# A change to a kernel

A Trainium2 kernel in raw Bass. Each change is traced through the code before it is run; then its result is given, and at the end why.

## The inputs

From the reference program:

~~~python
kernel_name = 'mk_xattn_ffn_d1_seqx_r4_89e812'
~~~

The reference program's inputs, by name, type and shape:

~~~text
x: float32 [4, 512, 512]
ctx_512: float32 [4, 512, 128]
L0_xattn_Wq: float32 [128, 128]
L0_xattn_Wk: float32 [128, 128]
L0_xattn_gamma_raw: float32 []
L0_ffn_router_w: float32 [512, 32]
L0_ffn_router_bias: float32 [32]
L0_ffn_w_gate: float32 [32, 512, 256]
L0_ffn_w_up: float32 [32, 512, 256]
L0_ffn_w_down: float32 [32, 256, 512]
L0_ffn_sw_gate: float32 [512, 512]
L0_ffn_sw_up: float32 [512, 512]
L0_ffn_sw_down: float32 [512, 512]
~~~

## The kernel

This version passes the check below. Parts that the changes do not touch are left out, as marked.

~~~python
from contextlib import ExitStack
import numpy as np
import concourse.bass as bass
from concourse import mybir
F32 = mybir.dt.float32
F16 = mybir.dt.float16
ALU = mybir.AluOpType
I32 = mybir.dt.int32
ACT = mybir.ActivationFunctionType
AX = mybir.AxisListType
P = 128
HEADS = 4
TOP_K_RATIO = 0.3
EPS = 1e-5
GROUPS, TOP_GROUPS, TOP_EXPERTS = 8, 4, 8
ROUTED_SCALE = 2.5
NARROWINGS = 10
AT_ONCE = 5
BISECTIONS = 26
LOWEST = -3.0e38
W_SCALE = 256.0
class Chain:
    def __init__(self, engine, sem, base=0):
        self.engine, self.sem, self.base, self.n = engine, sem, base, 0
    def done(self, instruction):
        self.n += 1
        instruction.then_inc(self.sem, 1)
    def settle(self):
        self.engine.wait_ge(self.sem, self.base + self.n)
    def step(self, instruction):
        self.done(instruction)
        self.settle()
def xattn_moe_kernel(nc, x, ctx_in, Wq, Wk, gamma_raw, router_w, router_bias, w_gate, w_up, w_down,
                     sw_gate, sw_up, sw_down, out):
    B, N, H = x.shape
    D = ctx_in.shape[2]
    E, _, I = w_gate.shape
    SI = sw_gate.shape[1]
    RT = N // P
    KC = H // P
    IC = I // P
    TT = B * RT
    SH = SI // I
    EG = E // GROUPS
    KEEP = max(1, int(N * TOP_K_RATIO))
    LEAST = TT * TOP_EXPERTS
    PLAIN = LEAST + 2
    SKIP = 8
    NT = LEAST + E + 4
    XG = 4
    assert NARROWINGS % AT_ONCE == 0
    DVE_TILES = RT - 1
    WS = 4
    AHEAD = 2
    PIECES = 3
    QC = E * TT // P
    SIM_SCALE = 1.0 / (float(np.sqrt(np.float32(D // HEADS))) * HEADS)
    assert D == P and N == 512 and H == 512 and IC == 2
    with ExitStack() as stack:
        def sb(name, shape, dt=F32):
            return stack.enter_context(nc.sbuf_tensor(name, shape, dt))
        def sem(name):
            return stack.enter_context(nc.semaphore(name))
        bank = [stack.enter_context(nc.psum_tensor(f"bank{i}", [P, 512], F32)) for i in range(8)]
        xT16 = sb("xT16", [P, 2, KC, TT * P], F16)
        route = sb("route", [P, TT, E])
        acc = sb("acc", [P, TT, H])
        before = sb("before", [P, P])
        ones = sb("ones", [P, P])
# ... lines 70 to 84 left out
        xrows = nc.dram_tensor("xrows", [TT * P + P, H], F32).ap()
        table = nc.dram_tensor("table", [E * TT * P, 2], F32).ap()
        SEMS_B = ("cum_ready keys_ready records_ready scattered table_loaded counts_ready count_copied starts_ready "
                  "st_ready spread_ready onehot_ready ids_psum ids_copied tables_ready out_stored "
                  "first_loaded b_wload b_whi b_wlo gathered0 gathered1 gathered2 gathered3 xgT_ready xg_hi xg_lo "
                  "b_gu b_silu b_hid b_hidT b_hhi b_hlo b_down y_ready added_rows pchain echain")
        names = ("consts ident_zero small_loaded ctx_loaded x_loaded wT_ready wT_copied ctxT_ready hT_ready "
                 "qk_ready qk_copied sim_ready sim_copied sim16_ready dve_chain act_chain pool_chain gamma_ready var_ready sqrt_ready "
                 "coef_ready base_ready sig_ready adj_ready adjT_ready adjT_used mid_ready act_counted few_ready few_summed fallback0 fallback1 fallback2 fallback3 xn_ready xnT_ready xT32_ready "
                 "xhi_ready xlo_ready logits_ready scores_ready routed wload0 wload1 whi_ready wlo_ready gu_ready "
                 "silu_ready hid_ready hidT_ready hhi_ready hlo_ready down_ready added stored "
                 "rows_stored zeroed pool_consts "+SEMS_B).split()
        S = {n: sem(n) for n in names}
# ... lines 98 to 126 left out
        def convert_high(act, n):
            if isinstance(n, int) and n == 0:
                act.wait_ge(S["first_loaded"], 16 * PIECES)
            else:
                act.wait_ge(S["b_wload"], n * (16 * PIECES))
            for piece in range(2):
                nc.scalar.mul(gu_slot(n, 0, piece), stage_gu(n, piece), W_SCALE).then_inc(S["b_whi"], 1)
            nc.scalar.mul(dn_slot(n, 0), stage_dn(n), W_SCALE).then_inc(S["b_whi"], 1)
        def convert_low(dve, n):
            for piece in range(2):
                dve.wait_ge(S["b_whi"], PIECES * n + (piece + 1))
                nc.vector.scalar_tensor_tensor(gu_slot(n, 1, piece), stage_gu(n, piece), W_SCALE, gu_slot(n, 0, piece),
                                               ALU.mult, ALU.subtract).then_inc(S["b_wlo"], 16)
            dve.wait_ge(S["b_whi"], PIECES * n + PIECES)
            nc.vector.scalar_tensor_tensor(dn_slot(n, 1), stage_dn(n), W_SCALE, dn_slot(n, 0),
                                           ALU.mult, ALU.subtract).then_inc(S["b_wlo"], 16)
        phase = stack.enter_context(ExitStack())
        def sb(name, shape, dt=F32):
            return phase.enter_context(nc.sbuf_tensor(name, shape, dt))
# ... lines 146 to 153 left out
        ctx_sb = sb("ctx_sb", [P, RT, D])
        x_sb = sb("x_sb", [P, RT, H])
        base = sb("base", [P, RT, H])
        hT = sb("hT", [P, N])
        qT = sb("qT", [P, N])
        kT = sb("kT", [P, N])
        sim = sb("sim", [P, RT, N])
        sim16 = sb("sim16", [P, DVE_TILES, N], F16)
        moved = sb("moved", [P, RT])
        adj = sb("adj", [P, RT, N])
        under = tmp = sb("under", [P, RT, N])
        xT32 = under[:, :, :].rearrange("p i (k t) -> p i k t", k=KC)
        junk = sb("junk", [P, RT, N], mybir.dt.bfloat16)
        act_junk = sb("act_junk", [P, RT - DVE_TILES, N], mybir.dt.bfloat16)
        xn = sb("xn", [P, RT, H])
        st6 = sb("st6", [P, RT, 6])
        mv = sb("mv", [P, RT, 2])
        ve = sb("ve", [P, RT])
        sd = sb("sd", [P, RT])
        rs = sb("rs", [P, RT])
        nt = sb("nt", [P, RT])
        nt2 = sb("nt2", [P, RT])
        coefA = sb("coefA", [P, RT])
        coefB = sb("coefB", [P, RT])
        mx = sb("mx", [P, RT])
        rng = sb("rng", [P, RT])
        lo = sb("lo", [P, RT])
        mid = sb("mid", [P, RT])
        below = sb("below", [P, RT])
        cnt = sb("cnt", [P, RT])
        act_cnt = sb("act_cnt", [P, RT])
        dlt = sb("dlt", [P, RT])
        rank = sb("rank", [P, RT])
# ... lines 187 to 210 left out
        def _sl(b, i):
            return bass.ds(b * (RT * P) + i * P, P)
        def store_rows(sp, b):
            sp.wait_ge(S["xn_ready"], b + 1)
            sp.dma_start(xrows[b * N:(b + 1) * N, :].rearrange("(i p) h -> p i h", p=P), xn[:, :, :]).then_inc(S["rows_stored"], 16)
        with nc.Block() as block:
            @block.sync
            def _(sp):
                for i, w in enumerate((Wq, Wk)):
                    sp.dma_start(w_qk[:, i, :], w).then_inc(S["small_loaded"], 16)
                sp.dma_start(gcol[:, 0:1], gamma_raw.partition_broadcast(P)).then_inc(S["small_loaded"], 16)
                sp.dma_start(rw[:, :, :], router_w.rearrange("(k p) e -> p k e", p=P)).then_inc(S["small_loaded"], 16)
                sp.dma_start(bias[:, :], router_bias.partition_broadcast(P)).then_inc(S["small_loaded"], 16)
                sp.wait_ge(S["consts"], 3)
                sp.dma_start(xrows[TT * P:, :], zeros[:, :]).then_inc(S["rows_stored"], 16)
                sp.dma_start(out[TT * P:, :], zeros[:, :]).then_inc(S["zeroed"], 16)
                for c in range(2):
                    sp.dma_start(table.rearrange("(c p s) a -> c p (s a)", c=2, p=P)[c], zeros[:, 0:E * TT]).then_inc(S["zeroed"], 16)
                for b in range(B):
                    sp.wait_ge(S["ctxT_ready"], b)
                    sp.dma_start(ctx_sb[:, :, :], ctx_in.rearrange("b (i p) d -> b p i d", p=P)[bass.ds(b, 1)].rearrange("b p i d -> (b p) i d")).then_inc(S["ctx_loaded"], 16)
                    sp.wait_ge(S["base_ready"], b * RT)
                    sp.dma_start(x_sb[:, :, :], x.rearrange("b (i p) h -> b p i h", p=P)[bass.ds(b, 1)].rearrange("b p i h -> (b p) i h")).then_inc(S["x_loaded"], 16)
                    if b >= 1:
                        store_rows(sp, b - 1)
                load(sp, 0, 0, sw_gate[:, 0:I], sw_up[:, 0:I], sw_down[0:I, :])
                store_rows(sp, B - 1)
                sp.wait_ge(S["rows_stored"], 16 * (B + 1))
                sp.wait_ge(S["zeroed"], 48)
            @block.gpsimd
            def _(pool):
                nc.gpsimd.memset(ident[:, :], 0.0).then_inc(S["ident_zero"], 1)
                pool.wait_ge(S["ident_zero"], 1)
                nc.gpsimd.affine_select(out=ident[:, :], in_=ident[:, :], compare_op=ALU.not_equal, fill=1.0,
                                        base=0, pattern=[[-1, P]], channel_multiplier=1).then_inc(S["consts"], 1)
                nc.gpsimd.memset(zeros[:, :], 0.0).then_inc(S["consts"], 1)
                nc.gpsimd.memset(gs[:, :, GROUPS:], LOWEST).then_inc(S["consts"], 1)
                nc.gpsimd.memset(ones_col[:, :], 1.0).then_inc(S["consts"], 1)
                nc.gpsimd.iota(one_to_8i[:, :], [[1, 8]], base=1, channel_multiplier=0).then_inc(S["consts"], 1)
                ch = Chain(pool, S["echain"])
                ch.done(nc.gpsimd.memset(ones[:, :], 1.0))
                ch.done(nc.gpsimd.memset(before[:, :], 1.0))
                ch.done(nc.gpsimd.memset(expand[:, :], 1.0))
                ch.done(nc.gpsimd.iota(slot_base[:, :], [[TT * P, E]], base=1, channel_multiplier=0))
                ch.done(nc.gpsimd.iota(row_id[:, :], [[P, TT]], base=1, channel_multiplier=1))
                ch.done(nc.gpsimd.iota(trash[:, :], [[0, 1]], base=TT * P + 1, channel_multiplier=1))
                ch.done(nc.gpsimd.iota(tile_no[:, :], [[1, NT]], base=0, channel_multiplier=0))
                ch.done(nc.gpsimd.iota(j_of[:, :], [[0, 1]], base=0, channel_multiplier=1))
                ch.settle()
                ch.done(nc.gpsimd.affine_select(out=before[:, :], in_=before[:, :], compare_op=ALU.is_ge, fill=0.0, base=-1,
                                         pattern=[[1, P]], channel_multiplier=-1))
                ch.step(nc.gpsimd.affine_select(out=expand[:, :], in_=expand[:, :], compare_op=ALU.is_ge, fill=0.0, base=0,
                                         pattern=[[1, TT * E]], channel_multiplier=-TT))
                nc.gpsimd.affine_select(out=expand[:, :], in_=expand[:, :], compare_op=ALU.is_ge, fill=0.0, base=TT - 1,
                                 pattern=[[-1, TT * E]], channel_multiplier=TT).then_inc(S["pool_consts"], 1)
                for b in range(B):
                    pool.wait_ge(S["coef_ready"], b + 1)
                    pool.wait_ge(S["x_loaded"], b * 16 + 16)
                    pool.wait_ge(S["xn_ready"], b)
                    for i in range(RT):
                        nc.gpsimd.tensor_scalar(base[:, i, :], x_sb[:, i, :], coefA[:, i:i + 1], coefB[:, i:i + 1],
                                                ALU.mult, ALU.add).then_inc(S["base_ready"], 1)
            @block.tensor
            def _(pe):
                pe.wait_ge(S["consts"], 1)
                pe.wait_ge(S["small_loaded"], 5 * 16)
                for i in range(2):
                    nc.tensor.transpose(bank[1][:, i * D:(i + 1) * D], w_qk[:, i, :], ident[:, :]).then_inc(S["wT_ready"], 1)
                pe.wait_ge(S["wT_copied"], 1)
                def queries_keys(b):
                    pe.wait_ge(S["ctx_loaded"], b * 16 + 16)
                    for i in range(RT):
                        t = nc.tensor.transpose(bank[0][:, i * P:(i + 1) * P], ctx_sb[:, i, :], ident[:, :])
                    t.then_inc(S["ctxT_ready"], 1)
                    pe.wait_ge(S["hT_ready"], b + 1)
                    if b >= 2:
                        pe.wait_ge(S["xT32_ready"], RT * (b - 1))
                    for i in range(2):
                        nc.tensor.matmul(bank[1 + i][:, :], w_qkT[:, i, :], hT[:, :], start=True, stop=True).then_inc(S["qk_ready"], 1)
                def similarities(b):
                    pe.wait_ge(S["qk_copied"], 2 * b + 2)
                    if b >= 1:
                        pe.wait_ge(S["adjT_used"], RT * b)
                    for i in range(RT):
                        nc.tensor.matmul(bank[3 + i][:, :], qT[:, i * P:(i + 1) * P], kT[:, :], start=True, stop=True).then_inc(S["sim_ready"], 1)
                queries_keys(0)
                similarities(0)
                pe.wait_ge(S["consts"], 5)
                for b in range(B):
                    if b + 1 < B:
                        queries_keys(b + 1)
                    pe.wait_ge(S["few_ready"], b + 1)
                    nc.tensor.matmul(bank[7][0:1, P:P + RT], ones_col[:, :], few[:, :], start=True, stop=True).then_inc(S["few_summed"], 1)
                    pe.wait_ge(S["sim_copied"], RT * b + RT)
                    pe.wait_ge(S["adj_ready"], RT * b + RT)
                    for i in range(RT):
                        for j in range(RT):
                            t = nc.tensor.transpose(bank[3 + i][:, j * P:(j + 1) * P], adj[:, j, i * P:(i + 1) * P], ident[:, :])
                        t.then_inc(S["adjT_ready"], 1)
                    if b + 1 < B:
                        similarities(b + 1)
                    pe.wait_ge(S["xn_ready"], b + 1)
                    for i in range(RT):
                        if i >= 2:
                            pe.wait_ge(S["xT32_ready"], RT * b + i - 1)
                        for k in range(KC):
                            t = nc.tensor.transpose(bank[1 + i % 2][:, k * P:(k + 1) * P], xn[:, i, k * P:(k + 1) * P], ident[:, :])
                        t.then_inc(S["xnT_ready"], 1)
                    if b >= 1:
                        pe.wait_ge(S["scores_ready"], b)
                    for i in range(RT):
                        pe.wait_ge(S["xT32_ready"], RT * b + i + 1)
                        for k in range(KC):
                            t = nc.tensor.matmul(bank[7][:, i * E:(i + 1) * E], xT32[:, i, k, :], rw[:, k, :],
                                                 start=(k == 0), stop=(k == KC - 1))
                    t.then_inc(S["logits_ready"], 1)
            @block.scalar
            def _(act):
                act.wait_ge(S["small_loaded"], 5 * 16)
                nc.scalar.activation(gcol[:, 1:2], gcol[:, 0:1], ACT.Sigmoid).then_inc(S["gamma_ready"], 1)
                def root():
                    roots = act_roots[0] = act_roots[0] + 1
                    act.wait_ge(S["var_ready"], roots)
                    nc.scalar.activation(sd[:, :], ve[:, :], ACT.Sqrt).then_inc(S["sqrt_ready"], 1)
                def queries_keys(b):
                    act.wait_ge(S["ctxT_ready"], b + 1)
                    nc.scalar.copy(hT[:, :], bank[0][:, :]).then_inc(S["hT_ready"], 1)
                    for i, t in enumerate((qT, kT)):
                        act.wait_ge(S["qk_ready"], 2 * b + i + 1)
                        nc.scalar.copy(t[:, :], bank[1 + i][:, :]).then_inc(S["qk_copied"], 1)
                def similarities(b):
                    if b >= 1:
                        act.wait_ge(S["adj_ready"], RT * b)
                    for i in range(RT):
                        act.wait_ge(S["sim_ready"], RT * b + i + 1)
                        nc.scalar.mul(sim[:, i, :], bank[3 + i][:, :], SIM_SCALE).then_inc(S["sim_copied"], 1)
                    act.wait_ge(S["sim_copied"], RT * b + RT)
                    nc.scalar.copy(sim16[:, :, :], sim[:, 0:DVE_TILES, :]).then_inc(S["sim16_ready"], 1)
                    if b >= 1:
                        act.wait_ge(S["adjT_used"], RT * b)
                    nc.scalar.activation(adj[:, :, :], sim[:, :, :], ACT.Sigmoid).then_inc(S["sig_ready"], 1)
                act_roots = [0]
                queries_keys(0)
                root()
                similarities(0)
                for b in range(B):
                    with act.Fori(0, NARROWINGS - AT_ONCE + 1, AT_ONCE) as first:
                        for u, i in [(u, i) for u in range(AT_ONCE) for i in range(DVE_TILES, RT)]:
                            act.wait_ge(S["mid_ready"], first + (u + b * (NARROWINGS + 1) + 1))
                            nc.scalar.activation(act_junk[:, i - DVE_TILES, :], sim[:, i, :], ACT.Sign, bias=mid[:, i:i + 1], scale=-1.0,
                                                 accum_out=act_cnt[:, i:i + 1]).then_inc(S["act_counted"], 1)
                    if b + 1 < B:
                        queries_keys(b + 1)
                    else:
                        convert_high(act, 0)
                    root()
                    if b + 1 < B:
                        root()
                    for i in range(RT):
                        act.wait_ge(S["xT32_ready"], RT * b + i + 1)
                        nc.scalar.copy(xT16[:, 0, :, _sl(b, i)], xT32[:, i, :, :]).then_inc(S["xhi_ready"], 1)
                    act.wait_ge(S["logits_ready"], b + 1)
                    nc.scalar.activation(scores[:, :, :], bank[7][:, 0:RT * E].rearrange("p (i e) -> p i e", e=E),
                                         ACT.Sigmoid).then_inc(S["scores_ready"], 1)
                    if b + 1 < B:
                        similarities(b + 1)
            @block.vector
            def _(dve):
                dve.wait_ge(S["wT_ready"], 2)
                nc.vector.tensor_copy(w_qkT[:, :, :], bank[1][:, 0:2 * D].rearrange("p (a d) -> p a d", a=2)).then_inc(S["wT_copied"], 1)
                dve.wait_ge(S["gamma_ready"], 1)
                ch = Chain(dve, S["dve_chain"])
                ch.done(nc.vector.tensor_scalar(gcol[:, 2:3], gcol[:, 1:2], -1.0, 1.0, ALU.mult, ALU.add))
                ch.step(nc.vector.tensor_scalar(gcol[:, 3:4], gcol[:, 1:2], 0.5, None, ALU.mult))
                dve.wait_ge(S["consts"], 5)
                ch.step(nc.vector.tensor_copy(one_to_8[:, :], one_to_8i[:, :]))
                v = nc.vector
                def variances():
                    for i in range(RT):
                        ch.done(v.bn_aggr(mv[:, i, :], st6[:, i, :]))
                    ch.settle()
                    v.tensor_scalar(ve[:, :], mv[:, :, 1], EPS, None, ALU.add).then_inc(S["var_ready"], 1)
                def inverse_std(nth):
                    dve.wait_ge(S["var_ready"], nth)
                    dve.wait_ge(S["sqrt_ready"], nth)
                    ch.step(v.reciprocal(rs[:, :], sd[:, :]))
                    ch.step(v.tensor_tensor(nt[:, :], rs[:, :], rs[:, :], ALU.mult))
                    ch.step(v.tensor_tensor(nt2[:, :], nt[:, :], ve[:, :], ALU.mult))
                    ch.step(v.tensor_scalar(nt[:, :], nt2[:, :], -0.5, 1.5, ALU.mult, ALU.add))
                    ch.step(v.tensor_tensor(rs[:, :], rs[:, :], nt[:, :], ALU.mult))
                def x_variances(b):
                    dve.wait_ge(S["x_loaded"], b * 16 + 16)
                    for i in range(RT):
                        ch.done(v.bn_stats(st6[:, i, :], x_sb[:, i, :]))
                    ch.settle()
                    variances()
                def coefficients(b):
                    inverse_std(2 * b + 1)
                    ch.step(v.tensor_scalar(nt[:, :], rs[:, :], gcol[:, 2:3], None, ALU.mult))
                    ch.done(v.tensor_scalar(coefA[:, :], nt[:, :], 1.0, None, ALU.add))
                    v.scalar_tensor_tensor(coefB[:, :], nt[:, :], -1.0, mv[:, :, 0], ALU.mult, ALU.mult).then_inc(S["coef_ready"], 1)
                def batch(b):
                    dve.wait_ge(S["sim_copied"], RT * b + RT)
                    ch.done(v.tensor_reduce(mx[:, :], sim[:, :, :], AX.X, ALU.max))
                    ch.step(v.tensor_reduce(lo[:, :], sim[:, :, :], AX.X, ALU.min))
                    ch.step(v.tensor_tensor(rng[:, :], mx[:, :], lo[:, :], ALU.subtract))
                    ch.done(v.tensor_scalar(rng[:, :], rng[:, :], 0.5, None, ALU.mult))
                    ch.done(v.scalar_tensor_tensor(moved[:, :], lo[:, :], -1.0, mx[:, :], ALU.mult, ALU.max))
                    ch.step(v.tensor_tensor(mid[:, :], mx[:, :], lo[:, :], ALU.add))
                    ch.done(v.tensor_scalar(moved[:, :], moved[:, :], 2.0 ** -11, None, ALU.mult))
                    v.tensor_scalar(mid[:, :], mid[:, :], 0.5, None, ALU.mult).then_inc(S["mid_ready"], 1)
                    per = DVE_TILES + 4
                    mids = b * (NARROWINGS + 1)
                    dve.wait_ge(S["sim16_ready"], b + 1)
                    with dve.Fori(0, NARROWINGS - AT_ONCE + 1, AT_ONCE) as first:
                        for u in range(AT_ONCE):
                            it = first + u
                            inner = Chain(dve, S["dve_chain"], it * per + (ch.base + ch.n))
                            dve.wait_ge(S["mid_ready"], it + (mids + 1))
                            inner.done(v.scalar_tensor_tensor(below[:, :], rng[:, :], -0.5, mid[:, :], ALU.mult, ALU.add))
                            for i in range(DVE_TILES):
                                inner.done(v.tensor_scalar(junk[:, i, :], sim16[:, i, :], mid[:, i:i + 1], 0.0, ALU.is_ge, ALU.add,
                                                           accum_out=cnt[:, i:i + 1]))
                            inner.settle()
                            inner.done(v.scalar_tensor_tensor(dlt[:, 0:DVE_TILES], cnt[:, 0:DVE_TILES], KEEP - 0.5, rng[:, 0:DVE_TILES], ALU.is_ge, ALU.mult))
                            dve.wait_ge(S["act_counted"], (it + (b * NARROWINGS + 1)) * (RT - DVE_TILES))
                            inner.step(v.scalar_tensor_tensor(dlt[:, DVE_TILES:], act_cnt[:, DVE_TILES:], N - 2 * KEEP + 1.0, rng[:, DVE_TILES:], ALU.is_le, ALU.mult))
                            v.tensor_tensor(mid[:, :], below[:, :], dlt[:, :], ALU.add).then_inc(S["mid_ready"], 1)
                            inner.step(v.tensor_scalar(rng[:, :], rng[:, :], 0.5, None, ALU.mult))
                            assert inner.n == per
                    ch.n += per * NARROWINGS
                    dve.wait_ge(S["mid_ready"], mids + NARROWINGS + 1)
                    ch.step(v.tensor_tensor(rng[:, :], rng[:, :], moved[:, :], ALU.add))
                    ch.step(v.tensor_tensor(mid[:, :], mid[:, :], rng[:, :], ALU.add))
                    for i in range(RT):
                        ch.done(v.tensor_scalar(junk[:, i, :], sim[:, i, :], mid[:, i:i + 1], 0.0, ALU.is_ge, ALU.add,
                                                accum_out=cnt[:, i:i + 1]))
                    ch.settle()
                    for i in range(RT):
                        ch.done(v.scalar_tensor_tensor(under[:, i, :], junk[:, i, :], LOWEST, sim[:, i, :], ALU.mult, ALU.add))
                    ch.settle()
                    for i in range(RT):
                        ch.done(v.max(top8[:, i, :], under[:, i, :]))
                    ch.step(v.tensor_scalar(rank[:, :], cnt[:, :], -1.0, float(KEEP), ALU.mult, ALU.add))
                    ch.step(v.tensor_tensor(at_rank[:, :, :], one_to_8[:, :].unsqueeze(1).to_broadcast([P, RT, 8]),
                                            rank[:, :].unsqueeze(2).to_broadcast([P, RT, 8]), ALU.is_equal))
                    v.tensor_reduce(few[:, :], at_rank[:, :, :], AX.X, ALU.add).then_inc(S["few_ready"], 1)
                    ch.step(v.tensor_tensor(top8[:, :, :], top8[:, :, :], at_rank[:, :, :], ALU.mult))
                    ch.step(v.tensor_reduce(lo[:, :], top8[:, :, :], AX.X, ALU.add))
                    dve.wait_ge(S["few_summed"], b + 1)
                    ch.step(v.tensor_reduce(missed[:, :], bank[7][0:1, P:P + RT], AX.X, ALU.add))
                    ch.step(v.tensor_scalar(missed_i[:, :], missed[:, :], -1.0, float(N), ALU.mult, ALU.add))
                    with dve.If(dve.value_load(missed_i[0:1, 0:1], min_val=0, max_val=N) > 0):
                        own = Chain(dve, S[f"fallback{b}"])
                        own.step(v.tensor_reduce(lo[:, :], sim[:, :, :], AX.X, ALU.min))
                        own.step(v.tensor_tensor(rng[:, :], mx[:, :], lo[:, :], ALU.subtract))
                        own.step(v.tensor_scalar(rng[:, :], rng[:, :], 0.5, None, ALU.mult))
                        per = RT + 4
                        with dve.Fori(0, BISECTIONS) as it:
                            inner = Chain(dve, S[f"fallback{b}"], it * per + own.n)
                            inner.step(v.tensor_tensor(mid[:, :], lo[:, :], rng[:, :], ALU.add))
                            for i in range(RT):
                                inner.done(v.tensor_scalar(junk[:, i, :], sim[:, i, :], mid[:, i:i + 1], 0.0, ALU.is_ge, ALU.add,
                                                           accum_out=cnt[:, i:i + 1]))
                            inner.settle()
                            inner.step(v.scalar_tensor_tensor(dlt[:, :], cnt[:, :], KEEP - 0.5, rng[:, :], ALU.is_ge, ALU.mult))
                            inner.done(v.tensor_tensor(lo[:, :], lo[:, :], dlt[:, :], ALU.add))
                            inner.step(v.tensor_scalar(rng[:, :], rng[:, :], 0.5, None, ALU.mult))
                            assert inner.n == per
                    dve.wait_ge(S["sig_ready"], b + 1)
                    for i in range(RT):
                        v.scalar_tensor_tensor(adj[:, i, :], sim[:, i, :], lo[:, i:i + 1], adj[:, i, :],
                                               ALU.is_ge, ALU.mult).then_inc(S["adj_ready"], 1)
                    dve.wait_ge(S["adj_ready"], RT * b + RT)
                    dve.wait_ge(S["base_ready"], RT * b + RT)
                    for i in range(RT):
                        dve.wait_ge(S["adjT_ready"], RT * b + i + 1)
                        v.tensor_tensor(tmp[:, i, :], adj[:, i, :], bank[3 + i][:, :], ALU.add).then_inc(S["adjT_used"], 1)
                    dve.wait_ge(S["adjT_used"], RT * b + RT)
                    for i in range(RT):
                        ch.done(v.scalar_tensor_tensor(acc[:, b * RT + i, :], tmp[:, i, :], gcol[:, 3:4], base[:, i, :], ALU.mult, ALU.add))
                    ch.settle()
                    for i in range(RT):
                        ch.done(v.bn_stats(st6[:, i, :], acc[:, b * RT + i, :]))
                    ch.settle()
                    variances()
                    inverse_std(2 * b + 2)
                    if b >= 1:
                        dve.wait_ge(S["rows_stored"], 16 * b + 16)
                    for i in range(RT):
                        t = v.tensor_scalar(xn[:, i, :], acc[:, b * RT + i, :], mv[:, i, 0:1], rs[:, i:i + 1],
                                            ALU.subtract, ALU.mult)
                        if i < RT - 1:
                            ch.done(t)
                    t.then_inc(S["xn_ready"], 1)
                    dve.wait_ge(S["xn_ready"], b + 1)
                    if b + 1 < B:
                        x_variances(b + 1)
                    def low_part(i):
                        dve.wait_ge(S["xhi_ready"], RT * b + i + 1)
                        v.tensor_tensor(xT16[:, 1, :, _sl(b, i)], xT32[:, i, :, :], xT16[:, 0, :, _sl(b, i)],
                                        ALU.subtract).then_inc(S["xlo_ready"], 1)
                    for i in range(RT):
                        dve.wait_ge(S["xnT_ready"], RT * b + i + 1)
                        v.tensor_copy(xT32[:, i, :, :], bank[1 + i % 2][:, :].rearrange("p (k t) -> p k t", k=KC)).then_inc(S["xT32_ready"], 1)
                        if i:
                            low_part(i - 1)
                    low_part(RT - 1)
                    if b + 1 < B:
                        coefficients(b + 1)
                    else:
                        convert_low(dve, 0)
                    dve.wait_ge(S["scores_ready"], b + 1)
                    ch.step(v.tensor_tensor(sg[:, :, :], scores[:, :, :], bias[:, :].unsqueeze(1).to_broadcast([P, RT, E]), ALU.add))
                    q = sg[:, :, :].rearrange("p i (g a c) -> p i g a c", a=2, c=2)
                    for c in range(RT):
                        ch.done(v.tensor_tensor(pmx[:, c, :, :], q[:, c, :, :, 0], q[:, c, :, :, 1], ALU.max))
                        ch.done(v.tensor_tensor(pmn[:, c, :, :], q[:, c, :, :, 0], q[:, c, :, :, 1], ALU.min))
                    ch.settle()
                    ch.done(v.tensor_tensor(t1[:, :, :], pmx[:, :, :, 0], pmx[:, :, :, 1], ALU.max))
                    ch.done(v.tensor_tensor(t2[:, :, :], pmx[:, :, :, 0], pmx[:, :, :, 1], ALU.min))
                    ch.step(v.tensor_tensor(t3[:, :, :], pmn[:, :, :, 0], pmn[:, :, :, 1], ALU.max))
                    ch.step(v.tensor_tensor(t2[:, :, :], t2[:, :, :], t3[:, :, :], ALU.max))
                    ch.step(v.tensor_tensor(gs[:, :, 0:GROUPS], t1[:, :, :], t2[:, :, :], ALU.add))
                    for i in range(RT):
                        ch.done(v.max(g8[:, i, :], gs[:, i, 0:GROUPS]))
                    ch.settle()
                    ch.step(v.memset(g8[:, :, TOP_GROUPS:], LOWEST))
                    for i in range(RT):
                        ch.done(v.match_replace(gtaken[:, i, :], g8[:, i, :], gs[:, i, :], LOWEST))
                    ch.settle()
                    ch.step(v.tensor_scalar(gkeep[:, :, :], gtaken[:, :, 0:GROUPS], LOWEST / 2, None, ALU.is_le))
                    for i in range(RT):
                        ch.done(v.tensor_tensor(masked[:, i, :].rearrange("p (g c) -> p g c", c=EG), sg[:, i, :].rearrange("p (g c) -> p g c", c=EG),
                                                gkeep[:, i, :].unsqueeze(2).to_broadcast([P, GROUPS, EG]), ALU.mult))
                    ch.settle()
                    for i in range(RT):
                        ch.done(v.max(e8[:, i, :], masked[:, i, :]))
                    ch.settle()
                    for i in range(RT):
                        ch.done(v.match_replace(etaken[:, i, :], e8[:, i, :], masked[:, i, :], LOWEST))
                    ch.settle()
                    ch.done(v.tensor_scalar(chosen[:, b * RT:(b + 1) * RT, :], etaken[:, :, :], LOWEST / 2, None, ALU.is_le))
                    ch.step(v.scalar_tensor_tensor(wsel[:, :, :], etaken[:, :, :], LOWEST / 2, scores[:, :, :], ALU.is_le, ALU.mult))
                    ch.step(v.tensor_reduce(wsum[:, :], wsel[:, :, :], AX.X, ALU.add))
                    ch.step(v.reciprocal(wsum[:, :], wsum[:, :]))
                    for i in range(RT):
                        t = v.tensor_scalar(route[:, bass.ds(b * RT + i, 1), 0:E].rearrange("p a e -> p (a e)"), wsel[:, i, :], wsum[:, i:i + 1], ROUTED_SCALE, ALU.mult, ALU.mult)
                        if i < RT - 1:
                            ch.done(t)
                    t.then_inc(S["routed"], 1)
                x_variances(0)
                coefficients(0)
                for b in range(B):
                    batch(b)
        phase.close()
        stage["gu"] = sb("stage_gu", [P, 2, KC, 2, I])
        stage["dn"] = sb("stage_dn", [P, 2, IC, H])
        silu = sb("silu", [P, 2, I])
        hid = sb("hid", [P, 2, I])
        hT16 = sb("hT16", [P, 2, 2, I], F16)
        xg = sb("xg", [P, XG, H])
        xgT = sb("xgT", [P, 2, 2, KC, P], F16)
        y = sb("y", [P, 2, H])
        carry = sb("carry", [P, 2, TT, E])
        key = sb("key", [P, TT, E])
        key8 = sb("key8", [P, TT, TOP_EXPERTS])
        key8i = sb("key8i", [P, TT, TOP_EXPERTS], I32)
# ... lines 579 to 597 left out
        GU, HT, DN = (0, 1), (2, 3), (4, 5)
        XB = (6, 7)
        OPEN = [6] + [2] * (SH - 1)
# ... lines 601 to 604 left out
        SN = SH * TT
        def info_of(engine, what, t):
            at = tile_info[0:1, what, t:t + 1] if isinstance(t, int) else tile_info[0:1, what, bass.ds(t, 1)]
            return engine.value_load(at, min_val=0, max_val=(E - 1, 1, 1)[what])
# ... lines 609 to 615 left out
        with nc.Block() as block:
            @block.sync
            def _(sp):
                for h in range(1, SH):
                    c = slice(h * I, (h + 1) * I)
                    load(sp, h, h % 2, sw_gate[:, c], sw_up[:, c], sw_down[c, :])
                for e in range(AHEAD):
                    load(sp, SH + e, (SH + e) % 2, w_gate[e], w_up[e], w_down[e])
                with sp.Fori(0, TT) as g:
                    sp.wait_ge(S["added"], g + ((SH - 1) * TT + 1))
                    sp.dma_start(out[bass.ds(g * P, P), :], acc[:, bass.ds(g, 1), :].rearrange("p a h -> p (a h)")).then_inc(S["out_stored"], 16)
                with sp.Fori(AHEAD, E - 1, 2) as e:
                    for i in range(2):
                        load(sp, e + (i + SH), (AHEAD + SH + i) % 2,
                             *(w[i:][bass.ds(e, 1)].rearrange("a k n -> (a k) n") for w in (w_gate, w_up, w_down)))
            @block.gpsimd
            def _(pool):
                g_ = nc.gpsimd
                for g in range(TT):
                    pool.wait_ge(S["records_ready"], g // RT + 1)
                    if g == 0:
                        pool.wait_ge(S["zeroed"], 48)
                    for k in range(TOP_EXPERTS):
                        g_.indirect_dma_start(table, bass.IndirectOffsetOnAxis(ap=key8i[:, g, k:k + 1], axis=0),
                                              record[:, g, k, :], None).then_inc(S["scattered"], 16)
                pool.wait_ge(S["scattered"], 16 * TT * TOP_EXPERTS)
                g_.dma_start(tab[:, :, :, :].rearrange("p c s a -> p c (s a)"), table.rearrange("(c p s) a -> p c (s a)", p=P, s=P)).then_inc(S["table_loaded"], 16)
                pool.wait_ge(S["tables_ready"], 1)
                pool.wait_ge(S["rows_stored"], 16 * (B + 1))
                pool.wait_ge(S["zeroed"], 48)
                def gather(t):
                    if t >= XG:
                        pool.wait_ge(S["xgT_ready"], t - XG + 1)
                    g_.indirect_dma_start(xg[:, t % XG, :], None, xrows,
                                          bass.IndirectOffsetOnAxis(ap=ids_i[:, t:t + 1], axis=0)).then_inc(S[f"gathered{t % XG}"], 16)
                def scatter(t):
                    pool.wait_ge(S["y_ready"], t + 1)
                    if t >= 1:
                        pool.wait_ge(S["added_rows"], t * 16)
                    g_.indirect_dma_start(out, bass.IndirectOffsetOnAxis(ap=ids_i[:, t:t + 1], axis=0), y[:, t % 2, :], None,
                                          compute_op=ALU.add).then_inc(S["added_rows"], 16)
                for t in range(XG + 1):
                    gather(t)
                pool.wait_ge(S["out_stored"], 16 * TT)
                for t in range(PLAIN - 1):
                    gather(t + XG + 1)
                    scatter(t)
                for group in range(PLAIN, LEAST + E, SKIP):
                    with pool.If(info_of(pool, 2, group) > 0):
                        for t in range(group, min(group + SKIP, LEAST + E)):
                            with pool.If(info_of(pool, 2, t) > 0):
                                gather(t + XG)
                                scatter(t - 1)
                pool.wait_ge(S["added_rows"], pool.value_load(results[0:1, 0:1], min_val=PLAIN - 1, max_val=LEAST + E) * 16)
# ... lines 670 to 700 left out
                def next_weights(t):
                    with act.If(info_of(act, 1, t) > 0):
                        convert_high(act, info_of(act, 0, t) + (SH + AHEAD))
# ... lines 704 to 723 left out
                def step(t, s):
                    gates(t, s)
                    split_rows(t + 2, s)
                    next_weights(t)
                    hidden(t, s)
                    result(t - 1, 1 - s)
# ... lines 730 to 738 left out
            def _(dve):
                v = nc.vector
                ch = Chain(dve, S["pchain"])
                def add_shared(n, g, s):
                    dve.wait_ge(S["down_ready"], n + 1)
                    a = acc[:, g, :] if isinstance(g, int) else acc[:, bass.ds(g, 1), :].rearrange("p a h -> p (a h)")
                    v.scalar_tensor_tensor(a, bank[DN[s]][:, :], 1.0 / W_SCALE, a, ALU.mult, ALU.add).then_inc(S["added"], 1)
                def shared(n, g, s):
# ... lines 747 to 753 left out
                    dve.wait_ge(S["hhi_ready"], n + 1)
                    v.tensor_tensor(hT16[:, s, 1, :], bank[HT[s]][:, 0:I], hT16[:, s, 0, :], ALU.subtract).then_inc(S["hlo_ready"], 1)
                def find_keys():
                    dve.wait_ge(S["pool_consts"], 1)
# ... lines 758 to 774 left out
                    for g in range(TT):
                        ch.done(v.max(key8[:, g, :], key[:, g, :]))
                    ch.settle()
                    ch.done(v.tensor_scalar(key8i[:, :, :], key8[:, :, :], -1.0, None, ALU.add))
                def find_records(b):
# ... lines 780 to 783 left out
                    ch.step(v.tensor_tensor(match[:, :, :, :], match[:, :, :, :],
                                            route[:, g, :].unsqueeze(2).to_broadcast([P, RT, TOP_EXPERTS, E]), ALU.mult))
                    ch.step(v.tensor_reduce(record[:, g, :, 1], match[:, :, :, :], AX.X, ALU.add))
                    v.tensor_scalar(record[:, g, :, 1], record[:, g, :, 1], 1.0 / W_SCALE, None, ALU.mult).then_inc(S["records_ready"], 1)
                def count_tiles():
# ... lines 789 to 792 left out
                    ch.step(v.tensor_copy(n_e[:, :], n_t[:, :]))
                    v.tensor_scalar(st[:, 1:2], n_e[:, :], 1.0, None, ALU.max).then_inc(S["count_copied"], 1)
                def find_starts():
                    dve.wait_ge(S["starts_ready"], 1)
# ... lines 797 to 834 left out
                ch.done(v.tensor_scalar(tile_info[0:1, 2, :], tile_nof[0:1, :], in_use[0:1, 0:1], None, ALU.is_le))
                ch.step(v.tensor_scalar(results[:, :], in_use[:, :], PLAIN - 1.0, None, ALU.max))
                v.tensor_copy(tile_info[0:1, 1, :], bank[7][0:1, NT:2 * NT]).then_inc(S["tables_ready"], 1)
                def split_rows(t, s):
                    dve.wait_ge(S["xg_hi"], t + 1)
                    v.tensor_tensor(xgT[:, s, 1, :, :], bank[XB[s]][:, :].rearrange("p (k t) -> p k t", k=KC), xgT[:, s, 0, :, :],
                                    ALU.subtract).then_inc(S["xg_lo"], 1)
                def gates(t, s):
                    dve.wait_ge(S["b_silu"], t + 1)
# ... lines 844 to 847 left out
                def next_weights(t):
                    with dve.If(info_of(dve, 1, t) > 0):
                        convert_low(dve, info_of(dve, 0, t) + (SH + AHEAD))
                def hidden(t, s):
                    dve.wait_ge(S["b_hhi"], t + 1)
                    v.tensor_tensor(hT16[:, s, 1, :], bank[HT[s]][:, 0:I], hT16[:, s, 0, :], ALU.subtract).then_inc(S["b_hlo"], 1)
                dve.wait_ge(S["tables_ready"], 1)
                split_rows(0, 0)
# ... lines 856 to 861 left out
                def step(t, s):
                    gates(t, s)
                    split_rows(t + 2, s)
                    next_weights(t)
                    hidden(t, s)
# ... lines 867 to 884 left out
                def sum_starts():
                    pe.wait_ge(S["count_copied"], 1)
                    nc.tensor.matmul(bank[7][0:E, 0:1], before[0:E, 0:E], st[:, 1:2], start=True, stop=True).then_inc(S["starts_ready"], 1)
# ... lines 888 to 892 left out
                def gate_up(cols, s, ws):
                    return three(bank[GU[s]][:, :], lambda a, c: xT16[:, a, c, cols], lambda w, c: gu16[:, ws, w, c, :], KC)
# ... lines 895 to 898 left out
                def s_transposes(n, s):
                    pe.wait_ge(S["hid_ready"], n + 1)
                    transposes(s).then_inc(S["hidT_ready"], 1)
# ... lines 902 to 972 left out
                def step(t, i):
                    s = i % 2
                    rows_T(t + 2, s, i)
                    gate_up_of(t + 1, 1 - s)
                    hidden_T(t, s)
                    down_of(t - 1, 1 - s)
# ... lines 979 to 986 left out
_INS = ["x", "ctx_512", "L0_xattn_Wq", "L0_xattn_Wk", "L0_xattn_gamma_raw", "L0_ffn_router_w", "L0_ffn_router_bias",
        "L0_ffn_w_gate", "L0_ffn_w_up", "L0_ffn_w_down", "L0_ffn_sw_gate", "L0_ffn_sw_up", "L0_ffn_sw_down"]
_OUTS = [((4 * 512 + 128, 512), "float32")]
def kernel(**inputs):
# ... lines 991 to 996 left out
    for name in _INS:
# ... lines 998 to 1000 left out
        args.append(nc.dram_tensor(f"in_{name}_dram", a.shape, _mybir.dt.from_np(a.dtype), kind="ExternalInput").ap())
    for i, (shape, dtype) in enumerate(_OUTS):
        dt = _mybir.dt.from_np(_np.dtype(dtype))
        args.append(nc.dram_tensor(f"out_{i}_dram", shape, dt, kind="ExternalOutput").ap())
# ... lines 1005 to 1008 left out
~~~

## The check

Each version is built for the chip and then run in the instruction-level simulator with its race detector on. The run must end, and the outputs must be finite and agree with the reference within bounds. A version can fail by a data race, a semaphore race, a deadlock, NaN or inf, wrong values, a read of memory that it has not written, or a refusal by the build. The simulator fills memory that was never written with NaN and refuses most reads of bytes that still belong to an earlier tile.

## Change 1, to the kernel above

~~~diff
--- before.py
+++ after.py
@@ -14,8 +14,8 @@
 EPS = 1e-5
 GROUPS, TOP_GROUPS, TOP_EXPERTS = 8, 4, 8
 ROUTED_SCALE = 2.5
-NARROWINGS = 10
-AT_ONCE = 5
+NARROWINGS = 9
+AT_ONCE = 3
 BISECTIONS = 26
 LOWEST = -3.0e38
 W_SCALE = 256.0
@@ -48,6 +48,8 @@
     SKIP = 8
     NT = LEAST + E + 4
     XG = 4
+    ABOVE = 1.01 * ((N - KEEP) / KEEP) ** 0.5
+    BELOW = 1.01 * ((KEEP - 1) / (N - KEEP + 1)) ** 0.5
     assert NARROWINGS % AT_ONCE == 0
     DVE_TILES = RT - 1
     WS = 4
@@ -167,9 +169,10 @@
         act_junk = sb("act_junk", [P, RT - DVE_TILES, N], mybir.dt.bfloat16)
         xn = sb("xn", [P, RT, H])
         st6 = sb("st6", [P, RT, 6])
-        mv = sb("mv", [P, RT, 2])
-        ve = sb("ve", [P, RT])
-        sd = sb("sd", [P, RT])
+        x_st6 = sb("x_st6", [P, RT, 6])
+        mv = sb("mv", [P, 2, RT, 2])
+        ve = sb("ve", [P, 2, RT])
+        sd = sb("sd", [P, 2, RT])
         rs = sb("rs", [P, RT])
         nt = sb("nt", [P, RT])
         nt2 = sb("nt2", [P, RT])
@@ -331,7 +334,7 @@
                 def root():
                     roots = act_roots[0] = act_roots[0] + 1
                     act.wait_ge(S["var_ready"], roots)
-                    nc.scalar.activation(sd[:, :], ve[:, :], ACT.Sqrt).then_inc(S["sqrt_ready"], 1)
+                    nc.scalar.activation(sd[:, :, :], ve[:, :, :], ACT.Sqrt).then_inc(S["sqrt_ready"], 1)
                 def queries_keys(b):
                     act.wait_ge(S["ctxT_ready"], b + 1)
                     nc.scalar.copy(hT[:, :], bank[0][:, :]).then_inc(S["hT_ready"], 1)
@@ -344,15 +347,19 @@
                     for i in range(RT):
                         act.wait_ge(S["sim_ready"], RT * b + i + 1)
                         nc.scalar.mul(sim[:, i, :], bank[3 + i][:, :], SIM_SCALE).then_inc(S["sim_copied"], 1)
+                def rounded(b):
                     act.wait_ge(S["sim_copied"], RT * b + RT)
                     nc.scalar.copy(sim16[:, :, :], sim[:, 0:DVE_TILES, :]).then_inc(S["sim16_ready"], 1)
+                def sigmoids(b):
                     if b >= 1:
                         act.wait_ge(S["adjT_used"], RT * b)
                     nc.scalar.activation(adj[:, :, :], sim[:, :, :], ACT.Sigmoid).then_inc(S["sig_ready"], 1)
                 act_roots = [0]
                 queries_keys(0)
+                similarities(0)
                 root()
-                similarities(0)
+                rounded(0)
+                sigmoids(0)
                 for b in range(B):
                     with act.Fori(0, NARROWINGS - AT_ONCE + 1, AT_ONCE) as first:
                         for u, i in [(u, i) for u in range(AT_ONCE) for i in range(DVE_TILES, RT)]:
@@ -361,10 +368,12 @@
                                                  accum_out=act_cnt[:, i:i + 1]).then_inc(S["act_counted"], 1)
                     if b + 1 < B:
                         queries_keys(b + 1)
+                        similarities(b + 1)
                     else:
                         convert_high(act, 0)
                     root()
                     if b + 1 < B:
+                        rounded(b + 1)
                         root()
                     for i in range(RT):
                         act.wait_ge(S["xT32_ready"], RT * b + i + 1)
@@ -373,7 +382,7 @@
                     nc.scalar.activation(scores[:, :, :], bank[7][:, 0:RT * E].rearrange("p (i e) -> p i e", e=E),
                                          ACT.Sigmoid).then_inc(S["scores_ready"], 1)
                     if b + 1 < B:
-                        similarities(b + 1)
+                        sigmoids(b + 1)
             @block.vector
             def _(dve):
                 dve.wait_ge(S["wT_ready"], 2)
@@ -386,39 +395,42 @@
                 ch.step(nc.vector.tensor_copy(one_to_8[:, :], one_to_8i[:, :]))
                 v = nc.vector
                 def variances():
-                    for i in range(RT):
-                        ch.done(v.bn_aggr(mv[:, i, :], st6[:, i, :]))
-                    ch.settle()
-                    v.tensor_scalar(ve[:, :], mv[:, :, 1], EPS, None, ALU.add).then_inc(S["var_ready"], 1)
+                    v.tensor_scalar(ve[:, :, :], mv[:, :, :, 1], EPS, None, ALU.add).then_inc(S["var_ready"], 1)
                 def inverse_std(nth):
                     dve.wait_ge(S["var_ready"], nth)
                     dve.wait_ge(S["sqrt_ready"], nth)
-                    ch.step(v.reciprocal(rs[:, :], sd[:, :]))
+                    ch.step(v.reciprocal(rs[:, :], sd[:, 0, :]))
                     ch.step(v.tensor_tensor(nt[:, :], rs[:, :], rs[:, :], ALU.mult))
-                    ch.step(v.tensor_tensor(nt2[:, :], nt[:, :], ve[:, :], ALU.mult))
+                    ch.step(v.tensor_tensor(nt2[:, :], nt[:, :], ve[:, 0, :], ALU.mult))
                     ch.step(v.tensor_scalar(nt[:, :], nt2[:, :], -0.5, 1.5, ALU.mult, ALU.add))
                     ch.step(v.tensor_tensor(rs[:, :], rs[:, :], nt[:, :], ALU.mult))
+                def x_stats(b, tiles):
+                    dve.wait_ge(S["x_loaded"], b * 16 + 16)
+                    for i in tiles:
+                        ch.done(v.bn_stats(x_st6[:, i, :], x_sb[:, i, :]))
                 def x_variances(b):
-                    dve.wait_ge(S["x_loaded"], b * 16 + 16)
-                    for i in range(RT):
-                        ch.done(v.bn_stats(st6[:, i, :], x_sb[:, i, :]))
+                    dve.wait_ge(S["sim_copied"], RT * b + RT)
+                    for i in range(RT):
+                        ch.done(v.bn_stats(st6[:, i, :], sim[:, i, :]))
+                    ch.settle()
+                    for i in range(RT):
+                        ch.done(v.bn_aggr(mv[:, 0, i, :], x_st6[:, i, :]))
+                        ch.done(v.bn_aggr(mv[:, 1, i, :], st6[:, i, :]))
                     ch.settle()
                     variances()
                 def coefficients(b):
                     inverse_std(2 * b + 1)
                     ch.step(v.tensor_scalar(nt[:, :], rs[:, :], gcol[:, 2:3], None, ALU.mult))
                     ch.done(v.tensor_scalar(coefA[:, :], nt[:, :], 1.0, None, ALU.add))
-                    v.scalar_tensor_tensor(coefB[:, :], nt[:, :], -1.0, mv[:, :, 0], ALU.mult, ALU.mult).then_inc(S["coef_ready"], 1)
+                    v.scalar_tensor_tensor(coefB[:, :], nt[:, :], -1.0, mv[:, 0, :, 0], ALU.mult, ALU.mult).then_inc(S["coef_ready"], 1)
+                def bracket(b):
+                    ch.done(v.tensor_scalar(rng[:, :], sd[:, 1, :], (ABOVE + BELOW) / 2, None, ALU.mult))
+                    v.scalar_tensor_tensor(mid[:, :], sd[:, 1, :], (ABOVE - BELOW) / 2, mv[:, 1, :, 0], ALU.mult, ALU.add).then_inc(S["mid_ready"], 1)
+                    dve.wait_ge(S["mid_ready"], b * (NARROWINGS + 1) + 1)
+                    ch.step(v.scalar_tensor_tensor(moved[:, :], mid[:, :], -1.0, mid[:, :], ALU.mult, ALU.max))
+                    ch.step(v.tensor_tensor(moved[:, :], moved[:, :], rng[:, :], ALU.add))
+                    ch.done(v.tensor_scalar(moved[:, :], moved[:, :], 2.0 ** -11, None, ALU.mult))
                 def batch(b):
-                    dve.wait_ge(S["sim_copied"], RT * b + RT)
-                    ch.done(v.tensor_reduce(mx[:, :], sim[:, :, :], AX.X, ALU.max))
-                    ch.step(v.tensor_reduce(lo[:, :], sim[:, :, :], AX.X, ALU.min))
-                    ch.step(v.tensor_tensor(rng[:, :], mx[:, :], lo[:, :], ALU.subtract))
-                    ch.done(v.tensor_scalar(rng[:, :], rng[:, :], 0.5, None, ALU.mult))
-                    ch.done(v.scalar_tensor_tensor(moved[:, :], lo[:, :], -1.0, mx[:, :], ALU.mult, ALU.max))
-                    ch.step(v.tensor_tensor(mid[:, :], mx[:, :], lo[:, :], ALU.add))
-                    ch.done(v.tensor_scalar(moved[:, :], moved[:, :], 2.0 ** -11, None, ALU.mult))
-                    v.tensor_scalar(mid[:, :], mid[:, :], 0.5, None, ALU.mult).then_inc(S["mid_ready"], 1)
                     per = DVE_TILES + 4
                     mids = b * (NARROWINGS + 1)
                     dve.wait_ge(S["sim16_ready"], b + 1)
@@ -460,8 +472,11 @@
                     dve.wait_ge(S["few_summed"], b + 1)
                     ch.step(v.tensor_reduce(missed[:, :], bank[7][0:1, P:P + RT], AX.X, ALU.add))
                     ch.step(v.tensor_scalar(missed_i[:, :], missed[:, :], -1.0, float(N), ALU.mult, ALU.add))
+                    if b + 1 < B:
+                        x_stats(b + 1, range(0, RT // 2))
                     with dve.If(dve.value_load(missed_i[0:1, 0:1], min_val=0, max_val=N) > 0):
                         own = Chain(dve, S[f"fallback{b}"])
+                        own.done(v.tensor_reduce(mx[:, :], sim[:, :, :], AX.X, ALU.max))
                         own.step(v.tensor_reduce(lo[:, :], sim[:, :, :], AX.X, ALU.min))
                         own.step(v.tensor_tensor(rng[:, :], mx[:, :], lo[:, :], ALU.subtract))
                         own.step(v.tensor_scalar(rng[:, :], rng[:, :], 0.5, None, ALU.mult))
@@ -483,6 +498,8 @@
                                                ALU.is_ge, ALU.mult).then_inc(S["adj_ready"], 1)
                     dve.wait_ge(S["adj_ready"], RT * b + RT)
                     dve.wait_ge(S["base_ready"], RT * b + RT)
+                    if b + 1 < B:
+                        x_stats(b + 1, range(RT // 2, RT))
                     for i in range(RT):
                         dve.wait_ge(S["adjT_ready"], RT * b + i + 1)
                         v.tensor_tensor(tmp[:, i, :], adj[:, i, :], bank[3 + i][:, :], ALU.add).then_inc(S["adjT_used"], 1)
@@ -492,13 +509,16 @@
                     ch.settle()
                     for i in range(RT):
                         ch.done(v.bn_stats(st6[:, i, :], acc[:, b * RT + i, :]))
+                    ch.settle()
+                    for i in range(RT):
+                        ch.done(v.bn_aggr(mv[:, 0, i, :], st6[:, i, :]))
                     ch.settle()
                     variances()
                     inverse_std(2 * b + 2)
                     if b >= 1:
                         dve.wait_ge(S["rows_stored"], 16 * b + 16)
                     for i in range(RT):
-                        t = v.tensor_scalar(xn[:, i, :], acc[:, b * RT + i, :], mv[:, i, 0:1], rs[:, i:i + 1],
+                        t = v.tensor_scalar(xn[:, i, :], acc[:, b * RT + i, :], mv[:, 0, i, 0:1], rs[:, i:i + 1],
                                             ALU.subtract, ALU.mult)
                         if i < RT - 1:
                             ch.done(t)
@@ -518,6 +538,7 @@
                     low_part(RT - 1)
                     if b + 1 < B:
                         coefficients(b + 1)
+                        bracket(b + 1)
                     else:
                         convert_low(dve, 0)
                     dve.wait_ge(S["scores_ready"], b + 1)
@@ -559,8 +580,10 @@
                         if i < RT - 1:
                             ch.done(t)
                     t.then_inc(S["routed"], 1)
+                x_stats(0, range(RT))
                 x_variances(0)
                 coefficients(0)
+                bracket(0)
                 for b in range(B):
                     batch(b)
         phase.close()
~~~

### Trace

**Step 1. Hunks in order.**
- Constants: `NARROWINGS` 10 to 9, `AT_ONCE` 5 to 3; new `ABOVE`, `BELOW`.
- Buffers: new `x_st6`; `mv`, `ve`, `sd` gain a dimension of 2.
- ACT `root` takes the square root of both halves.
- ACT `similarities` is split into `similarities`, `rounded`, `sigmoids`. The first part for b+1 moves ahead of `root()`. Touches `sim`, `sim16`, `adj`, banks 3..6.
- DVE `variances`, `inverse_std`, `x_variances`, `coefficients` use the new halves. `x_variances` also takes statistics of `sim`.
- DVE `bracket` replaces the min/max start of `batch`; it writes `rng`, `mid`, `moved` and increments `mid_ready`.
- `x_stats(b+1)` is placed in two halves within batch b.
- The fallback computes `mx` itself.
- Acc statistics go to half 0 of `mv`.
- Calls before the loop are extended.

**Step 2. Loop counts.** RT = 4 and DVE_TILES = 3. The assert gives 9 % 3 = 0. `Fori(0, 7, 3)` visits 0, 3, 6, so `it` is 0..8 on both engines. Per iteration DVE counts below 1, three counts, dlt 1, dlt step 1, rng step 1, which is 7 = `per`; `ch.n += 63`. `mid_ready` per batch is 1 from `bracket` plus 9, which is NARROWINGS + 1. For b = 1, `bracket` waits 11, ACT's first trip waits 0+0+10+1 = 11, and the wait after the loop is 10+9+1 = 20. `act_counted` for b = 1, it = 0 waits 10 after 9 increments in batch 0. The counts agree.

**Step 3. Does the start deadlock?** ACT runs `queries_keys(0)`, `similarities(0)`, `root()`. DVE runs `x_stats(0)`, then `x_variances(0)` waiting `sim_copied` 4, which ACT supplies before it asks for `var_ready` 1. DVE issued the `wT_copied` copy earlier, so PE can produce q and k. Then `sqrt_ready` 1 releases `coefficients(0)` and `bracket(0)`. ACT goes on to `rounded(0)`. No cycle.

**Step 4. Does ACT overwrite `sim` too early in batch b?** `similarities(b+1)` first waits `adj_ready` at 4(b+1). All DVE readers of `sim` for b (counts, under, fallback, mask) precede or are those increments, with settles between. ACT's own Sign reads were waited through `act_counted`, and its Sigmoid read through `sig_ready`. For `sim16` the loop's readers settled before the mask. The new place is safe by `act.wait_ge(S["adj_ready"], RT * b)`.

**Step 5. Middle-trip cycle, b = 1.** ACT waits `sim_ready` 9..12. PE issues these after `adjT_used` 8 and `qk_copied` 6. `qk_copied` comes from ACT's preceding `queries_keys(2)`. `adjT_used` 8 needs `adjT_ready`, `base_ready` 8 and `adj_ready` 8; base needs `coef_ready` 2, given at the end of batch 0. None needs a later square root. DVE then waits `sqrt_ready` 4 in `inverse_std(4)`, and ACT reaches that `root()` after its copies. PE's `few` matmul waits only on `queries_keys(2)`, whose `xT32_ready` 4 is from batch 0. Next, `x_variances(2)` waits `sim_copied` 12, already produced before root 4, and its `var_ready` 5 feeds the second root. No cycle. At b = 3 ACT has one root, number 8, matching `inverse_std(8)`.

**Step 6. Is `adj` still protected?** `sigmoids(b+1)` waits `adjT_used` 4(b+1), and DVE had waited `adjT_ready` before those adds, so PE and DVE reads are over. Its `sim` input was waited in `rounded`. Banks 3..6 are rewritten by PE transposes only after `sim_copied` 4b+4, and by similarities only after `adjT_used`.

**Step 7. `x_sb` and the new stats.** Within batch 0, `x_stats(1)` waits `x_loaded` 32. SP loads that after `ctxT_ready` 1 and `base_ready` 4; Pool's base for b = 0 needs only `coef_ready` 1, `x_loaded` 16. For b = 1 SP first passes `store_rows(0)`, needing `xn_ready` 1, done in batch 0. So no hang. Could the load for b+2 overtake a read? It waits for base(b+1), which waits `coef_ready`, after the `ch.settle()` in `x_variances(b+1)`. `x_st6` is rewritten only after its earlier aggregates were settled. The increments on `dve_chain` before the `If` are unconditional; the branch uses `fallback{b}` alone. Inside it `own.n` is 4, and `own.step` on `lo` settles `mx` as well.

**Step 8. Halves of `mv`, `ve`, `sd`.** The first `variances()` reads both halves, after both `bn_aggr` sets and a settle, so no NaN is read. In the middle of batch b, half 1 is stale but written; `sd` half 1 is rewritten by ACT. Are DVE's readers of `sd[:, 1, :]` finished? `bracket(b)` waits `mid_ready` and its `ch.step` covers the `rng` write, before any later `var_ready`. `inverse_std` waits `var_ready` before anything writes `mv` again, closing the `ve` read. The `coefB` read of `mv[:, 0, :, 0]` is closed through coef_ready, Pool, then `base_ready` before the acc aggregate. xn reads of `mv` and `rs` are closed by the `xn_ready` wait and the settle in `x_variances`. `st6` is rewritten from `sim` after its aggregate settled. Writes go in order, with `inverse_std(nth)` numbers 1, 2, 3 matching root order.

**Step 9. `mid` and `rng` written in the tail of batch b.** ACT's Sign reads of `mid` were all waited via `act_counted`; DVE reads were settled, fallback included. Routing code uses neither. `moved` is read in a settled step. In `bracket`, `moved` is read back after steps; its last `done` is covered by the first `inner.settle()`, whose base includes `ch.n`. DVE's removed `sim_copied` wait at batch start is replaced by the one in `x_variances`, earlier on the same queue.

**Step 10. Values.** KEEP = 153. The k-th largest of N lies between mean - s·sqrt(152/360) and mean + s·sqrt(359/153) for population s. ABOVE ≈ 1.547, BELOW ≈ 0.656; the half width is 1.10 s and the centre mean + 0.445 s, as `bracket` writes. Epsilon only widens, and the 1% covers the `Sqrt` error. After 9 halvings the half width is about 0.0022 s, against roughly 3 s/1024 before. `moved` is (|mid| + rng)·2^-11, bounding every value in the bracket, so the fp16 rounding slack holds. Rank then normally stays within 8; a row outside gives `few` zero and enters the fallback, which has fresh `mx` and `lo`. Values hold.

**Step 11. Legality and space.** `bn_stats` reads 512 fp32 of SBUF and `bn_aggr` writes 2 values; `mv[:, :, :, 1]` is a strided read with the partition first. ACT's Sqrt is on plain SBUF. Growth is 160 bytes per partition before any padding; the total cannot be formed from the printed lines. The left-out helpers are not altered.

**Step 12. Forecast.** No fault was found. The riskiest access is ACT's early write of `sim` for b+1, closed by the `adj_ready` wait in `similarities`; next is DVE's wait on `sim_copied` before the xn copies, closed by ACT producing it before the root. The version is expected to pass.

Verdict before the run: it passes the check (chance of passing: 88 in 100).

### Result

The version passed the check.

## Why change 1 passed

A near version deadlocked:

~~~text
DeadlockException: Deadlock detected!
simulate(): machine quiescent with 37 timeline(s) still parked — deadlock:
  core 0 I-117: parked on SemWait { wait: SyncWait { sync_type: semaphore, id: 120, ant_name: Some("coef_ready"), wait_mode: sem_ge_imm, wait_value: Some(1), wait_reg: None }, receive_overhead_ns: 8 }
  core 0 I-170: parked on SemWait { wait: SyncWait { sync_type: semaphore, id: 108, ant_name: Some("hT_ready"), wait_mode: sem_ge_imm, wait_value: Some(2), wait_reg: None }, receive_overhead_ns: 29 }
[cut]
~~~

From that version to this one:

~~~diff
--- before.py
+++ after.py
@@ -357,6 +357,6 @@
                 act_roots = [0]
                 queries_keys(0)
+                similarities(0)
                 root()
-                similarities(0)
                 rounded(0)
                 sigmoids(0)
~~~

`x_variances` now takes statistics of `sim`. DVE therefore waits `dve.wait_ge(S["sim_copied"], RT * b + RT)` before `variances()` increments `var_ready`, and ACT's `root()` waits on `var_ready`. The copies that raise `sim_copied` run on ACT too, so they must stand ahead of the matching `root()`. At the start, `similarities(0)` before `root()` supplies `sim_copied` 4. In the loop, `similarities(b + 1)` stands before both roots.

The near version calls `root()` first. ACT waits for `var_ready` 1, DVE waits for `sim_copied` 4, and the copies sit behind ACT's wait.

The message prints two followers, likely these. Pool's base loop is parked on `coef_ready` 1, which DVE gives only after `inverse_std(1)`. PE in `queries_keys(1)` is parked on `hT_ready` 2, which ACT gives only after the stuck root. The ACT and DVE waits are in the cut part, so the cycle itself is read from the code.

The deciding rule comes from the code: each engine meets its own waits in program order, so an increment placed behind a wait cannot help to satisfy it. Overwriting `sim` early is kept safe by `act.wait_ge(S["adj_ready"], RT * b)`.

On a chip. No chip run of this version is shown, and a pass in the simulator leaves that open.

The trace in hindsight. The forecast was right. Step 3 decided it: it traced ACT supplying `sim_copied` 4 "before it asks for `var_ready` 1", the order that the near version reverses. Step 5 carried this to the middle trip.

Step 5 is false in "PE's `few` matmul waits only on `queries_keys(2)`": `pe.wait_ge(S["few_ready"], b + 1)` also stands before it, value 2 there. DVE gives it without a root, so no cycle follows.

Step 4 is false in "all DVE readers of `sim` for b (counts, under, fallback, mask)": the `bn_stats` reads in `x_variances` are missing, and its `ch.settle()` closes them.

Step 10's rank staying within 8 was an estimate. The pass settles the values for the check's inputs, and that the build finds the space that step 11 could not total.

To carry over. When a statistic of a second buffer is folded into a handshake between two engines, check that the producer engine fills that buffer before its own wait on the handshake, both in the prologue and in every loop trip.
